# Redistribution of the routing set-up over VectorE, ScalarE and GpSimd, an earlier second transpose evacuation, and a VectorE path for the closing residual add

A Trainium2 kernel in raw Bass, reviewed for correctness before it was run.

## The reference

~~~python
import numpy as np
import jax
import jax.numpy as jnp
def _softmax(x, axis=-1):
    return jax.nn.softmax(x, axis=axis)
def _gelu(x):
    return jax.nn.gelu(x, approximate=True)
def _silu(x):
    return jax.nn.silu(x)
def _sigmoid(x):
    return jax.nn.sigmoid(x)
def _layernorm(x, axis=-1, eps=1e-05):
    m = jnp.mean(x, axis=axis, keepdims=True)
    v = jnp.var(x, axis=axis, keepdims=True)
    return (x - m) / jnp.sqrt(v + eps)
def _scatter_add(tgt, idx, src, axis=0):
    return tgt.at[idx].add(src)
def _segment_sum(src, seg, n):
    return jax.ops.segment_sum(src, seg, n)
kernel_name = 'mk_cond_resid_d1_seqx_r4_8e56b4'
def setup_inputs(seed: int=0):
    np.random.seed(seed)
    _w = jnp.asarray
    def _rec_inputs():
        import jax
        import jax.numpy as jnp
        _rk = jax.random.key(seed)
        x = -0.0003929 + 0.9999 * jax.random.normal(jax.random.fold_in(_rk, 1), (4, 512, 256), jnp.float32)
        _lenS = 512 - jax.random.randint(jax.random.fold_in(_rk, 7), (4,), 0, max(1, 512 // 4) + 1, jnp.int32)
        _lenS2 = 512 - jax.random.randint(jax.random.fold_in(_rk, 8), (4,), 0, max(1, 512 // 4) + 1, jnp.int32)
        itok_BxS_2_50255 = jax.random.randint(jax.random.fold_in(_rk, 11), (4, 512), 2, 12564, jnp.int32)
        cond_1024 = -0.00920427 + 1.00102 * jax.random.normal(jax.random.fold_in(_rk, 12), (4, 256), jnp.float32)
        return (x, itok_BxS_2_50255, cond_1024)
    x, itok_BxS_2_50255, cond_1024 = _rec_inputs()
    def _L0_cond_setup():
        import jax, jax.numpy as jnp
        import numpy as np
        HASH_PRIME = 5099
        MIN_CAPACITY = 4
        key = jax.random.key(seed)
        ks = jax.random.split(key, 8)
        B, T, D, F, E = (8, 512, 256, 512, 16)
        return {'x': jax.random.normal(ks[0], (B, T, D), dtype=jnp.float32), 'token_ids': jax.random.randint(ks[1], (B, T), 0, 50257, dtype=jnp.int32), 'shift_state': jax.random.normal(ks[2], (B, D), dtype=jnp.float32), 'time_maa_k': jax.random.uniform(ks[3], (D,), dtype=jnp.float32), 'time_maa_r': jax.random.uniform(ks[4], (D,), dtype=jnp.float32), 'w_recept': jax.random.normal(ks[5], (D, D), dtype=jnp.float32) * 0.02, 'w_key': jax.random.normal(ks[6], (E, D, F), dtype=jnp.float32) * 0.02, 'w_value': jax.random.normal(ks[7], (E, F, D), dtype=jnp.float32) * 0.02}
    _L0_cond_all = _L0_cond_setup()
    _L0_cond_in = {k: v for k, v in _L0_cond_all.items() if k in ('time_maa_k', 'time_maa_r', 'w_recept', 'w_key', 'w_value')}
    del _L0_cond_all
    return {'x': x, 'itok_BxS_2_50255': itok_BxS_2_50255, 'cond_1024': cond_1024, 'L0_cond_time_maa_k': _L0_cond_in['time_maa_k'], 'L0_cond_time_maa_r': _L0_cond_in['time_maa_r'], 'L0_cond_w_recept': _L0_cond_in['w_recept'], 'L0_cond_w_key': _L0_cond_in['w_key'], 'L0_cond_w_value': _L0_cond_in['w_value']}
def reference(x, itok_BxS_2_50255, cond_1024, L0_cond_time_maa_k, L0_cond_time_maa_r, L0_cond_w_recept, L0_cond_w_key, L0_cond_w_value):
    import jax
    import jax.numpy as jnp
    def _L0_cond_ref(x, token_ids, shift_state, time_maa_k, time_maa_r, w_recept, w_key, w_value):
        import jax, jax.numpy as jnp
        import numpy as np
        HASH_PRIME = 5099
        MIN_CAPACITY = 4
        B, T, D = x.shape
        E = w_key.shape[0]
        N = B * T
        C = max(MIN_CAPACITY, N // E)
        xprev = jnp.concatenate([shift_state[:, None, :], x[:, :-1]], axis=1)
        dxprev = xprev - x
        xk = x + dxprev * time_maa_k
        xr = x + dxprev * time_maa_r
        e_idx = token_ids.reshape(N).astype(jnp.int32) * HASH_PRIME % E
        onehot = (e_idx[:, None] == jnp.arange(E, dtype=jnp.int32)[None, :]).astype(jnp.int32)
        pos = jnp.take_along_axis(jnp.cumsum(onehot, axis=0), e_idx[:, None], axis=1)[:, 0] - 1
        keep = pos < C
        slot = jnp.where(keep, e_idx * C + pos, E * C)
        xk_flat = xk.reshape(N, D)
        buf = jnp.zeros((E * C + 1, D), dtype=x.dtype).at[slot].set(xk_flat)
        expert_in = buf[:E * C].reshape(E, C, D)
        h = jnp.square(jax.nn.relu(jnp.einsum('ecd,edf->ecf', expert_in, w_key)))
        expert_out = jnp.einsum('ecf,efd->ecd', h, w_value)
        out_pad = jnp.concatenate([expert_out.reshape(E * C, D), jnp.zeros((1, D), dtype=x.dtype)], axis=0)
        y = out_pad[slot].reshape(B, T, D)
        r = jax.nn.sigmoid(jnp.einsum('btd,ed->bte', xr, w_recept))
        return r * y
    x = x + _L0_cond_ref(x, itok_BxS_2_50255, cond_1024, L0_cond_time_maa_k, L0_cond_time_maa_r, L0_cond_w_recept, L0_cond_w_key, L0_cond_w_value)
    return x
_drawn_inputs = setup_inputs
def setup_inputs(seed=0):
    import zlib
    import numpy as np
    out = dict(_drawn_inputs(seed))
    spreads = {}
    factors = {'cond_1024': 8.0,
     'L0_cond_time_maa_k': 5.961,
     'L0_cond_time_maa_r': 8.0,
     'L0_cond_w_recept': 8.0,
     'L0_cond_w_key': 3.406,
     'L0_cond_w_value': 3.107}
    for name, (base, spread) in spreads.items():
        noise = np.random.default_rng([zlib.crc32(name.encode()), seed]).standard_normal(out[name].shape)
        drawn = base * np.exp(spread * noise) if base else spread * noise
        out[name] = jnp.asarray(drawn.astype(out[name].dtype))
    for name, factor in factors.items():
        out[name] = (out[name] * factor).astype(out[name].dtype)
    return out
~~~

## The kernel before

This version passed the check below.

~~~python
from contextlib import ExitStack
import concourse.bass as bass
from concourse import mybir
P = 128
HASH_PRIME = 5099
ALU = mybir.AluOpType
ACT = mybir.ActivationFunctionType
AX_X = mybir.AxisListType.X
F32 = mybir.dt.float32
F32R = mybir.dt.float32r
BF16 = mybir.dt.bfloat16
I32 = mybir.dt.int32
U32 = mybir.dt.uint32
SLOTS = 4
def build(nc, x, pairs, ids, consts, weights, out):
    B, T, D = x.shape
    N = B * T
    E = weights.shape[0]
    DK = D // P
    F = weights.shape[2] // (2 * DK)
    FK = F // P
    C = N // E
    K = N // P
    assert C == P and DK == 2 and E == 16 and FK == 4 and K == 16
    NO_ROW = 2 * N
    ROUNDS = E // SLOTS
    out_rows = out.rearrange("b t d -> (b t) d")
    with ExitStack() as ctx:
        def sb(name, shape, dt=F32):
            return ctx.enter_context(nc.sbuf_tensor(name, shape, dt))
        def psum(name, cols):
            return ctx.enter_context(nc.psum_tensor(name, [P, cols], F32))
        def sem(name):
            return ctx.enter_context(nc.semaphore(name))
        tok = sb("tok", [P, K], I32)
        tok_low = sb("tok_low", [P, K], I32)
        etab3 = sb("etab3", [P, E, K], I32)
        etab = sb("etab", [P, E, K], I32)
        not_first = sb("not_first", [P, E, K], BF16)
        k_plus1 = sb("k_plus1", [P, E, K], BF16)
        p_times_k = sb("p_times_k", [P, 1])
        slot_no = sb("slot_no", [P, C], BF16)
        earlier = sb("earlier", [P, P])
        ident = sb("ident", [P, P])
        onehot = sb("onehot", [P, E, K], BF16)
        running = sb("running", [P, E, K])
        ranked = sb("ranked", [P, E, K])
        ranked_own = sb("ranked_own", [P, E, K])
        rank = sb("rank", [P, K])
        in_slot = sb("in_slot", [P, K, C], BF16)
        base_val = sb("base_val", [P, K, E], BF16)
        k_val = sb("k_val", [P, K, E], BF16)
        empty_far = sb("empty_far", [P, E])
        gather_idx = sb("gather_idx", [P, E + 2], I32)
        scatter_idx = sb("scatter_idx", [P, E], I32)
        act_warm = sb("act_warm", [P, 1])
        cst = sb("cst", [P, DK * D + 2 * DK])
        wt = [sb(f"wt{s}", [P, 2 * DK * F]) for s in range(SLOTS)]
        pair = [sb(f"pair{s}", [P, 2 * D]) for s in range(SLOTS)]
        resid = [sb(f"resid{s}", [P, D]) for s in range(SLOTS)]
        orow = [sb(f"orow{s}", [P, D]) for s in range(SLOTS)]
        gcur = [sb(f"gcur{s}", [P, 1], I32) for s in range(SLOTS)]
        scur = [sb(f"scur{s}", [P, 1], I32) for s in range(SLOTS)]
        dx = [sb(f"dx{s}", [P, D]) for s in range(2)]
        xT = [sb(f"xT{s}", [P, DK * C]) for s in range(2)]
        xkT = [sb(f"xkT{s}", [P, DK * C]) for s in range(2)]
        xrT = [sb(f"xrT{s}", [P, DK * C]) for s in range(2)]
        relu = sb("relu", [P, FK * C])
        hT = sb("hT", [P, FK * C])
        w_rT_hi, w_rT_lo = (sb(f"w_rT_{x}", [P, DK * D], F32R) for x in ("hi", "lo"))
        xrT_hi, xrT_lo = ([sb(f"xrT_{x}{s}", [P, DK * C], F32R) for s in range(2)] for x in ("hi", "lo"))
        w2_hi, w2_lo = ([sb(f"w2_{x}{s}", [P, FK * D], F32R) for s in range(2)] for x in ("hi", "lo"))
        hT_hi, hT_lo = ([sb(f"hT_{x}{s}", [P, FK * C], F32R) for s in range(2)] for x in ("hi", "lo"))
        gate = [sb(f"gate{s}", [P, D]) for s in range(2)]
        gated = [sb(f"gated{s}", [P, D]) for s in range(2)]
        ps_tr = [psum(f"ps_tr{s}", 2 * DK * C) for s in range(2)]
        ps_h = [psum(f"ps_h{s}", 512) for s in range(2)]
        ps_r = [psum(f"ps_r{s}", 512) for s in range(2)]
        ps_y = [psum(f"ps_y{s}", 512) for s in range(2)]
        ps_base = ps_r[0][:, 0:E]
        ps_list = ps_r[1][:, 0:E]
        w_rT = cst[:, 0:DK * D]
        maa_k = cst[:, DK * D:DK * D + DK]
        maa_r = cst[:, DK * D + DK:DK * D + 2 * DK]
        tok_in = sem("tok_in")
        const_in = sem("const_in")
        out_filled = sem("out_filled")
        act_warm_set = sem("act_warm_set")
        tables = sem("tables")
        route = sem("route")
        base_done = sem("base_done")
        slots_ready = sem("slots_ready")
        pool_slots_ready = sem("pool_slots_ready")
        values_done = sem("values_done")
        list_done = sem("list_done")
        w_in = [sem(f"w_in{s}") for s in range(SLOTS)]
        pair_in = [sem(f"pair_in{s}") for s in range(SLOTS)]
        scattered = [sem(f"scattered{s}") for s in range(SLOTS)]
        dx_done = sem("dx_done")
        tr_done = sem("tr_done")
        xT_done = sem("xT_done")
        xk_done = sem("xk_done")
        xr_done = sem("xr_done")
        h_done = sem("h_done")
        relu_done = sem("relu_done")
        sq_done = sem("sq_done")
        hT_hi_done = sem("hT_hi_done")
        hT_lo_done = sem("hT_lo_done")
        w_rT_hi_done = sem("w_rT_hi_done")
        w_rT_lo_done = sem("w_rT_lo_done")
        xr_hi_done = sem("xr_hi_done")
        xr_lo_done = sem("xr_lo_done")
        w2_hi_done = sem("w2_hi_done")
        w2_lo_done = sem("w2_lo_done")
        r_done = sem("r_done")
        gate_done = sem("gate_done")
        y_done = sem("y_done")
        gated_done = sem("gated_done")
        gcur_done = sem("gcur_done")
        added = sem("added")
        resid_done = sem("resid_done")
        POOL_SLOTS = [k for k in range(K) if k % 8 in (2, 5, 7)]
        WARM_ROUNDS, WARM = 2, 7
        R_ONEHOT, R_RUNNING, R_RANK, R_LISTS = 4, 5, 8, 11
        def rounds(eng, body):
            for u in range(SLOTS):
                body(u, u)
            with eng.Fori(1, ROUNDS - 1) as i:
                loop_round[0] = i
                for u in range(SLOTS):
                    body(i * SLOTS + u, u)
            for u in range(SLOTS):
                body((ROUNDS - 1) * SLOTS + u, u)
        loop_round = [None]
        def round_of(e):
            return e // SLOTS if isinstance(e, int) else loop_round[0]
        def at_least(e, n):
            return e >= n if isinstance(e, int) else True
        def before(e, n):
            return e < n if isinstance(e, int) else True
        def fill(eng, batches):
            for b in batches:
                eng.dma_start(out[b].rearrange("(a t) d -> a (t d)", a=32),
                              x[b].rearrange("(a t) d -> a (t d)", a=32)).then_inc(out_filled, 16)
        block = ctx.enter_context(nc.Block())
        @block.sync
        def _(sp):
            sp.dma_start(tok[:, :], ids.rearrange("(p k) -> p k", k=K)).then_inc(tok_in, 16)
            for e in range(SLOTS):
                if e == 2:
                    sp.wait_ge(pair_in[0], 16)
                sp.dma_start(wt[e][:, :], weights[e]).then_inc(w_in[e], 16)
            fill(sp, range(1, B))
            with sp.Fori(1, ROUNDS) as i:
                for u in range(SLOTS):
                    sp.wait_ge(hT_lo_done, i * SLOTS + (u - SLOTS + 1))
                    sp.dma_start(wt[u][:, :], weights[bass.ds(i * SLOTS + u, 1)].rearrange("a p n -> (a p) n")
                                 ).then_inc(w_in[u], 16)
        @block.gpsimd
        def _(pool):
            pool.iota(etab3[:, :, :], [[pow(HASH_PRIME, -1, E), E], [0, K]], channel_multiplier=0).then_inc(tables, 1)
            pool.memset(not_first[:, :, :], 1.0).then_inc(tables, 1)
            pool.memset(earlier[:, :], 1.0).then_inc(tables, 1)
            pool.wait_ge(tables, 3)
            pool.memset(not_first[:, :, 0:1], 0.0).then_inc(tables, 1)
            pool.affine_select(out=earlier[:, :], in_=earlier[:, :], compare_op=ALU.is_gt, fill=0.0, base=0,
                               pattern=[[1, P]], channel_multiplier=-1).then_inc(tables, 1)
            pool.iota(p_times_k[:, :], [[0, 1]], channel_multiplier=K,
                      allow_small_or_imprecise_dtypes=True).then_inc(tables, 1)
            pool.iota(k_plus1[:, :, :], [[0, E], [1, K]], base=1, channel_multiplier=0,
                      allow_small_or_imprecise_dtypes=True).then_inc(tables, 1)
            pool.iota(slot_no[:, :], [[1, C]], base=1, channel_multiplier=0,
                      allow_small_or_imprecise_dtypes=True).then_inc(tables, 1)
            pool.memset(ident[:, :], 0.0).then_inc(tables, 1)
            pool.wait_ge(tables, 9)
            pool.affine_select(out=ident[:, :], in_=ident[:, :], compare_op=ALU.not_equal, fill=1.0, base=0,
                               pattern=[[-1, P]], channel_multiplier=1).then_inc(tables, 1)
            pool.wait_ge(route, R_ONEHOT)
            pool.wait_ge(tables, 10)
            pool.tensor_scalar(base_val[:, :, :].rearrange("p k e -> p e k"), onehot[:, :, :],
                               p_times_k[:, 0:1], None, ALU.mult).then_inc(values_done, 1)
            pool.tensor_tensor(k_val[:, :, :].rearrange("p k e -> p e k"), onehot[:, :, :],
                               k_plus1[:, :, :], ALU.mult).then_inc(values_done, 1)
            pool.wait_ge(route, R_RANK)
            for k in POOL_SLOTS:
                pool.tensor_scalar(in_slot[:, k, :], slot_no[:, :], rank[:, k:k + 1], None,
                                   ALU.is_equal).then_inc(pool_slots_ready, 1)
            last_row = pool.to_reg(N - 1)
            def gather(idx, slot):
                pool.indirect_dma_start(pair[slot][:, :], None, pairs,
                                        bass.IndirectOffsetOnAxis(ap=idx.bitcast(U32), axis=0),
                                        bounds_check=last_row, oob_is_err=False).then_inc(pair_in[slot], 16)
            def difference(e, slot, nth):
                pool.wait_ge(pair_in[slot], nth * 16)
                pool.wait_ge(tr_done, e - 1)
                pool.tensor_tensor(dx[slot % 2][:, :], pair[slot][:, 0:D], pair[slot][:, D:2 * D],
                                   ALU.subtract).then_inc(dx_done, 1)
            pool.wait_ge(route, R_LISTS)
            for e in range(SLOTS):
                gather(gather_idx[:, e:e + 1], e)
            pool.wait_ge(resid_done, 1)
            pool.wait_ge(gcur_done, 1)
            gather(gcur[0][:, :], 0)
            def step(e, u):
                if before(e, E - SLOTS):
                    pool.wait_ge(resid_done, e + 2)
                if before(e, E - 3):
                    difference(e + 3, (u + 3) % SLOTS, round_of(e) + (u + 3) // SLOTS + 1)
                if before(e, E - SLOTS):
                    pool.wait_ge(route, R_LISTS)
                    pool.wait_ge(gcur_done, e + 2)
                    gather(gcur[(u + 1) % SLOTS][:, :], (u + 1) % SLOTS)
                pool.wait_ge(gated_done, e + 1)
                if at_least(e, SLOTS):
                    pool.wait_ge(scattered[u], round_of(e) * 16)
                pool.tensor_tensor(orow[u][:, :], resid[u][:, :], gated[u % 2][:, :],
                                   ALU.add).then_inc(added, 1)
                pool.wait_ge(out_filled, 16 * B)
                pool.wait_ge(added, e + 1)
                pool.indirect_dma_start(out_rows, bass.IndirectOffsetOnAxis(ap=scur[u][:, :].bitcast(U32), axis=0),
                                        orow[u][:, :], None, bounds_check=last_row,
                                        oob_is_err=False).then_inc(scattered[u], 16)
            rounds(pool, step)
            for u in range(SLOTS):
                pool.wait_ge(scattered[u], ROUNDS * 16)
        @block.scalar
        def _(act):
            act.dma_start(cst[:, :], consts).then_inc(const_in, 16)
            fill(act, range(1))
            act.wait_ge(act_warm_set, 1)
            nc.scalar.activation(act_warm[:, :], act_warm[:, :], ACT.Sigmoid)
            def copy_xT(e, par):
                act.wait_ge(tr_done, e + 1)
                nc.scalar.activation(xT[par][:, :], ps_tr[par][:, 0:DK * C], ACT.Copy).then_inc(xT_done, 1)
            def round_xr(e, par):
                act.wait_ge(xr_done, e + 1)
                nc.scalar.activation(xrT_hi[par][:, :], xrT[par][:, :], ACT.Copy).then_inc(xr_hi_done, 1)
            def round_w2(e, u, nth):
                act.wait_ge(w_in[u], nth * 16)
                if at_least(e, 2):
                    act.wait_ge(y_done, e - 1)
                nc.scalar.activation(w2_hi[u % 2][:, :], wt[u][:, DK * F:2 * DK * F],
                                     ACT.Copy).then_inc(w2_hi_done, 1)
            def step(e, u):
                par, ahead = u % 2, (u + 1) % 2
                act.wait_ge(h_done, e + 1)
                nc.scalar.activation(relu[:, :], ps_h[par][:, 0:FK * C], ACT.Relu).then_inc(relu_done, 1)
                if before(e, E - 1):
                    copy_xT(e + 1, ahead)
                act.wait_ge(relu_done, e + 1)
                if at_least(e, 1):
                    act.wait_ge(hT_lo_done, e)
                nc.scalar.activation(hT[:, :], relu[:, :], ACT.Square).then_inc(sq_done, 1)
                act.wait_ge(sq_done, e + 1)
                if at_least(e, 2):
                    act.wait_ge(y_done, e - 1)
                nc.scalar.activation(hT_hi[par][:, :], hT[:, :], ACT.Copy).then_inc(hT_hi_done, 1)
                if before(e, E - 1):
                    round_xr(e + 1, ahead)
                    if at_least(e, 1):
                        round_w2(e + 1, (u + 1) % SLOTS, round_of(e) + (u + 1) // SLOTS + 1)
                act.wait_ge(r_done, e + 1)
                nc.scalar.activation(gate[par][:, :], ps_r[par][:, 0:D], ACT.Sigmoid).then_inc(gate_done, 1)
            act.wait_ge(const_in, 16)
            nc.scalar.activation(w_rT_hi[:, :], w_rT, ACT.Copy).then_inc(w_rT_hi_done, 1)
            for e in range(2):
                round_w2(e, e, 1)
            copy_xT(0, 0)
            round_xr(0, 0)
            rounds(act, step)
        @block.vector
        def _(dve):
            n_route = [0]
            def link(ins):
                n_route[0] += 1
                ins.then_inc(route, 1)
            def linked():
                dve.wait_ge(route, n_route[0])
            link(nc.vector.memset(gather_idx[:, E:E + 2], NO_ROW))
            nc.vector.memset(act_warm[:, :], 0.0).then_inc(act_warm_set, 1)
            dve.wait_ge(tables, 1)
            link(nc.vector.tensor_scalar(etab[:, :, :], etab3[:, :, :], E - 1, None, ALU.bitwise_and))
            dve.wait_ge(tok_in, 16)
            link(nc.vector.tensor_scalar(tok_low[:, :], tok[:, :], E - 1, None, ALU.bitwise_and))
            linked()
            link(nc.vector.tensor_tensor(onehot[:, :, :], etab[:, :, :],
                                         tok_low[:, :].rearrange("p (a k) -> p a k", a=1).broadcast_to([P, E, K]),
                                         ALU.is_equal))
            linked()
            dve.wait_ge(tables, 10)
            link(nc.vector.tensor_tensor_scan(running[:, :, :].rearrange("p e k -> p (e k)"),
                                              not_first[:, :, :].rearrange("p e k -> p (e k)"),
                                              onehot[:, :, :].rearrange("p e k -> p (e k)"),
                                              0.0, ALU.mult, ALU.add))
            linked()
            dve.wait_ge(base_done, 1)
            link(nc.vector.tensor_tensor(ranked[:, :, :], running[:, :, :],
                                         ps_base.rearrange("p (e a) -> p e a", a=1).broadcast_to([P, E, K]), ALU.add))
            linked()
            link(nc.vector.tensor_tensor(ranked_own[:, :, :], ranked[:, :, :], onehot[:, :, :], ALU.mult))
            linked()
            link(nc.vector.reduce_sum(rank[:, :], ranked_own[:, :, :].rearrange("p e k -> p k e"), AX_X))
            linked()
            for k in range(K):
                if k not in POOL_SLOTS:
                    nc.vector.tensor_scalar(in_slot[:, k, :], slot_no[:, :], rank[:, k:k + 1], None,
                                            ALU.is_equal).then_inc(slots_ready, 1)
            dve.wait_ge(list_done, 1)
            link(nc.vector.tensor_scalar(gather_idx[:, 0:E], ps_list, -1.0, 0.0, ALU.add, ALU.max))
            link(nc.vector.tensor_scalar(empty_far[:, :], ps_list, 0.0, float(NO_ROW), ALU.is_equal, ALU.mult))
            linked()
            link(nc.vector.scalar_tensor_tensor(scatter_idx[:, :], ps_list, -1.0, empty_far[:, :],
                                                ALU.add, ALU.add))
            assert n_route[0] == R_LISTS, n_route
            def lerp(par, dst, maa, done):
                dxT = ps_tr[par][:, DK * C:2 * DK * C]
                for k in range(DK):
                    cols = slice(k * C, (k + 1) * C)
                    ins = nc.vector.scalar_tensor_tensor(dst[par][:, cols], dxT[:, cols], maa[:, k:k + 1],
                                                         xT[par][:, cols], ALU.mult, ALU.add)
                ins.then_inc(done, 1)
            def rest(dst, whole, hi, done):
                nc.vector.tensor_tensor(dst, whole, hi.bitcast(F32), ALU.subtract).then_inc(done, 1)
            def rest_xr(e, par):
                dve.wait_ge(xr_hi_done, e + 1)
                rest(xrT_lo[par][:, :], xrT[par][:, :], xrT_hi[par][:, :], xr_lo_done)
            def rest_h(e, par):
                dve.wait_ge(hT_hi_done, e + 1)
                rest(hT_lo[par][:, :], hT[:, :], hT_hi[par][:, :], hT_lo_done)
            def rest_w2(e, u):
                dve.wait_ge(w2_hi_done, e + 1)
                rest(w2_lo[u % 2][:, :], wt[u][:, DK * F:2 * DK * F], w2_hi[u % 2][:, :], w2_lo_done)
            def first_difference(e):
                dve.wait_ge(pair_in[e], 16)
                if e == 2:
                    dve.wait_ge(tr_done, 1)
                nc.vector.tensor_tensor(dx[e % 2][:, :], pair[e][:, 0:D], pair[e][:, D:2 * D],
                                        ALU.subtract).then_inc(dx_done, 1)
            def lerp_k(e, u):
                dve.wait_ge(xT_done, e + 1)
                lerp(u % 2, xkT, maa_k, xk_done)
            def lerp_r(e, u):
                lerp(u % 2, xrT, maa_r, xr_done)
                nc.vector.tensor_copy(resid[u][:, :], pair[u][:, D:2 * D]).then_inc(resid_done, 1)
            def lerps(e, u):
                lerp_k(e, u)
                lerp_r(e, u)
            def next_list(e, u):
                nc.vector.tensor_copy(gcur[u][:, :], gather_idx[:, bass.ds(e, 1)]).then_inc(gcur_done, 1)
            def close(e, u, i):
                if not (isinstance(i, int) and i == 0):
                    dve.wait_ge(scattered[u], i * 16)
                nc.vector.tensor_copy(scur[u][:, :], scatter_idx[:, bass.ds(e, 1)])
                if before(e, E - SLOTS):
                    next_list(e + SLOTS + 2, (u + 2) % SLOTS)
                if at_least(e, 2):
                    dve.wait_ge(added, e - 1)
                dve.wait_ge(gate_done, e + 1)
                dve.wait_ge(y_done, e + 1)
                nc.vector.tensor_tensor(gated[u % 2][:, :], gate[u % 2][:, :], ps_y[u % 2][:, 0:D],
                                        ALU.mult).then_inc(gated_done, 1)
            def step(e, u):
                close(e, u, round_of(e))
                if before(e, E - 1):
                    rest_h(e + 1, (u + 1) % 2)
                if before(e, E - 2):
                    rest_xr(e + 2, u % 2)
                    rest_w2(e + 2, (u + 2) % SLOTS)
                if before(e, E - 3):
                    lerps(e + 3, (u + 3) % SLOTS)
            dve.wait_ge(const_in, 16)
            dve.wait_ge(w_rT_hi_done, 1)
            rest(w_rT_lo[:, :], w_rT, w_rT_hi[:, :], w_rT_lo_done)
            rest_w2(0, 0)
            for ahead in range(2):
                next_list(SLOTS + ahead, ahead)
            first_difference(0)
            first_difference(1)
            lerps(0, 0)
            lerp_k(1, 1)
            rest_xr(0, 0)
            first_difference(2)
            lerp_r(1, 1)
            rest_h(0, 0)
            rest_w2(1, 1)
            rest_xr(1, 1)
            lerps(2, 2)
            rounds(dve, step)
        @block.tensor
        def _(pe):
            pe.wait_ge(tables, 10)
            pe.wait_ge(route, R_RUNNING)
            nc.tensor.matmul(ps_base, earlier[:, :], running[:, :, K - 1], start=True, stop=True).then_inc(base_done, 1)
            pe.wait_ge(values_done, 2)
            for k in range(K):
                n_pool = sum(j <= k for j in POOL_SLOTS)
                if k in POOL_SLOTS:
                    pe.wait_ge(pool_slots_ready, n_pool)
                else:
                    pe.wait_ge(slots_ready, k + 1 - n_pool)
                nc.tensor.matmul(ps_list, in_slot[:, k, :], base_val[:, k, :],
                                 start=(k == 0), stop=False)
                ins = nc.tensor.matmul(ps_list, in_slot[:, k, :], k_val[:, k, :],
                                       start=False, stop=(k == K - 1))
            ins.then_inc(list_done, 1)
            def transpose(e, u):
                pe.wait_ge(dx_done, e + 1)
                for j, src in enumerate((pair[u][:, D:2 * D], dx[u % 2][:, :])):
                    for k in range(DK):
                        c0 = (j * DK + k) * C
                        ins = nc.tensor.transpose(ps_tr[u % 2][:, c0:c0 + C], src[:, k * P:(k + 1) * P], ident[:, :])
                ins.then_inc(tr_done, 1)
            def first_product(e, u, nth):
                w1 = wt[u][:, 0:DK * F].rearrange("p (k f) -> p k f", k=DK)
                pe.wait_ge(w_in[u], nth * 16)
                pe.wait_ge(xk_done, e + 1)
                for f in range(FK):
                    for k in range(DK):
                        ins = nc.tensor.matmul(ps_h[u % 2][:, f * C:(f + 1) * C], w1[:, k, f * P:(f + 1) * P],
                                               xkT[u % 2][:, k * C:(k + 1) * C], start=(k == 0), stop=(k == DK - 1))
                ins.then_inc(h_done, 1)
            def receptance(e, par):
                if at_least(e, 2):
                    pe.wait_ge(gated_done, e - 1)
                parts = ((xrT_hi, w_rT_hi), (xrT_hi, w_rT_lo), (xrT_lo, w_rT_hi))
                for n, (a, b) in enumerate(parts):
                    if n == 0:
                        pe.wait_ge(xr_hi_done, e + 1)
                    if n == 2:
                        pe.wait_ge(xr_lo_done, e + 1)
                    for k in range(DK):
                        ins = nc.tensor.matmul(ps_r[par][:, 0:D], a[par][:, k * C:(k + 1) * C],
                                               b[:, k * D:(k + 1) * D], start=(n == k == 0),
                                               stop=(n == 2 and k == DK - 1))
                ins.then_inc(r_done, 1)
            def second_product(e, par):
                if at_least(e, 2):
                    pe.wait_ge(gated_done, e - 1)
                parts = ((hT_hi, w2_hi, hT_hi_done), (hT_hi, w2_lo, w2_lo_done), (hT_lo, w2_hi, hT_lo_done))
                for n, (a, b, ready) in enumerate(parts):
                    if n == 0:
                        pe.wait_ge(w2_hi_done, e + 1)
                    pe.wait_ge(ready, e + 1)
                    for f in range(FK):
                        ins = nc.tensor.matmul(ps_y[par][:, 0:D], a[par][:, f * C:(f + 1) * C],
                                               b[par][:, f * D:(f + 1) * D], start=(n == f == 0),
                                               stop=(n == 2 and f == FK - 1))
                ins.then_inc(y_done, 1)
            def step(e, u):
                second_product(e, u % 2)
                if before(e, E - 1):
                    receptance(e + 1, (u + 1) % 2)
                if before(e, E - 2):
                    first_product(e + 2, (u + 2) % SLOTS, round_of(e) + (u + 2) // SLOTS + 1)
                if before(e, E - 3):
                    transpose(e + 3, (u + 3) % SLOTS)
            def keep_warm(n):
                for _ in range(n):
                    nc.tensor.matmul(ps_y[1][:, :], in_slot[:, 0, :], in_slot[:, 0:4, :], start=True, stop=True)
            with pe.Fori(0, WARM_ROUNDS):
                keep_warm(WARM)
            transpose(0, 0)
            keep_warm(2)
            transpose(1, 1)
            first_product(0, 0, 1)
            first_product(1, 1, 1)
            pe.wait_ge(w_rT_hi_done, 1)
            pe.wait_ge(w_rT_lo_done, 1)
            receptance(0, 0)
            transpose(2, 2)
            rounds(pe, step)
def kernel(x, itok_BxS_2_50255, cond_1024, L0_cond_time_maa_k, L0_cond_time_maa_r, L0_cond_w_recept,
           L0_cond_w_key, L0_cond_w_value):
    import numpy as np
    import concourse.bacc as bacc
    from concourse.bass_utils import run_bass_kernel_spmd
    x, cond, ids = np.asarray(x), np.asarray(cond_1024), np.asarray(itok_BxS_2_50255)
    w_r, w_k, w_v = (np.asarray(a) for a in (L0_cond_w_recept, L0_cond_w_key, L0_cond_w_value))
    B, T, D = x.shape
    E, _, F = w_k.shape
    DK, FK = D // P, F // P
    xprev = np.concatenate([cond[:, None, :], x[:, :-1]], axis=1)
    pairs = np.ascontiguousarray(np.concatenate([xprev, x], axis=2).reshape(B * T, 2 * D))
    w1 = w_k.reshape(E, DK, P, F).transpose(0, 2, 1, 3).reshape(E, P, DK * F)
    w2 = w_v.reshape(E, FK, P, D).transpose(0, 2, 1, 3).reshape(E, P, FK * D)
    weights = np.ascontiguousarray(np.concatenate([w1, w2], axis=2))
    w_rT = w_r.T.reshape(DK, P, D).transpose(1, 0, 2).reshape(P, DK * D)
    maa = [np.asarray(a).reshape(DK, P).T for a in (L0_cond_time_maa_k, L0_cond_time_maa_r)]
    consts = np.ascontiguousarray(np.concatenate([w_rT, *maa], axis=1))
    arrays = {"x": np.ascontiguousarray(x), "pairs": pairs, "ids": np.ascontiguousarray(ids.reshape(-1)), "consts": consts, "weights": weights}
    nc = bacc.Bacc("TRN2", target_bir_lowering=False, num_devices=1)
    args = [nc.dram_tensor(n, a.shape, mybir.dt.from_np(a.dtype), kind="ExternalInput").ap()
            for n, a in arrays.items()]
    out = nc.dram_tensor("out", (B, T, D), F32, kind="ExternalOutput").ap()
    build(nc, *args, out)
    r = run_bass_kernel_spmd(nc, [arrays], core_ids=[0])
    return r.results[0]["out"]
~~~

## The change

The change shortens the head and the tail of the kernel. The two value tables, `base_val` and `k_val`, move from GpSimd to VectorE. The sixteen slot one-hots are split three ways, with ScalarE building its share as `relu(1 - (rank - slot)^2)`. ScalarE also evacuates the second expert's transpose before the main loop. VectorE does the last expert's residual add right after its gating product, which saves a hop to GpSimd at the end.

~~~diff
--- before.py
+++ after.py
@@ -46,8 +46,9 @@
         running = sb("running", [P, E, K])
         ranked = sb("ranked", [P, E, K])
         ranked_own = sb("ranked_own", [P, E, K])
         rank = sb("rank", [P, K])
+        slot_dist = sb("slot_dist", [P, 3, C])
         in_slot = sb("in_slot", [P, K, C], BF16)
         base_val = sb("base_val", [P, K, E], BF16)
         k_val = sb("k_val", [P, K, E], BF16)
         empty_far = sb("empty_far", [P, E])
@@ -90,9 +91,10 @@
         route = sem("route")
         base_done = sem("base_done")
         slots_ready = sem("slots_ready")
         pool_slots_ready = sem("pool_slots_ready")
-        values_done = sem("values_done")
+        act_slots_ready = sem("act_slots_ready")
+        slot_dist_done = sem("slot_dist_done")
         list_done = sem("list_done")
         w_in = [sem(f"w_in{s}") for s in range(SLOTS)]
         pair_in = [sem(f"pair_in{s}") for s in range(SLOTS)]
         scattered = [sem(f"scattered{s}") for s in range(SLOTS)]
@@ -118,11 +120,11 @@
         gated_done = sem("gated_done")
         gcur_done = sem("gcur_done")
         added = sem("added")
         resid_done = sem("resid_done")
-        POOL_SLOTS = [k for k in range(K) if k % 8 in (2, 5, 7)]
+        POOL_SLOTS, ACT_SLOTS = (4, 8, 13), (5, 10, 15)
         WARM_ROUNDS, WARM = 2, 7
-        R_ONEHOT, R_RUNNING, R_RANK, R_LISTS = 4, 5, 8, 11
+        R_RUNNING, R_VALUES, R_RANK, R_LISTS = 5, 6, 9, 12
         def rounds(eng, body):
             for u in range(SLOTS):
                 body(u, u)
             with eng.Fori(1, ROUNDS - 1) as i:
@@ -174,14 +176,8 @@
             pool.memset(ident[:, :], 0.0).then_inc(tables, 1)
             pool.wait_ge(tables, 9)
             pool.affine_select(out=ident[:, :], in_=ident[:, :], compare_op=ALU.not_equal, fill=1.0, base=0,
                                pattern=[[-1, P]], channel_multiplier=1).then_inc(tables, 1)
-            pool.wait_ge(route, R_ONEHOT)
-            pool.wait_ge(tables, 10)
-            pool.tensor_scalar(base_val[:, :, :].rearrange("p k e -> p e k"), onehot[:, :, :],
-                               p_times_k[:, 0:1], None, ALU.mult).then_inc(values_done, 1)
-            pool.tensor_tensor(k_val[:, :, :].rearrange("p k e -> p e k"), onehot[:, :, :],
-                               k_plus1[:, :, :], ALU.mult).then_inc(values_done, 1)
             pool.wait_ge(route, R_RANK)
             for k in POOL_SLOTS:
                 pool.tensor_scalar(in_slot[:, k, :], slot_no[:, :], rank[:, k:k + 1], None,
                                    ALU.is_equal).then_inc(pool_slots_ready, 1)
@@ -209,13 +205,14 @@
                 if before(e, E - SLOTS):
                     pool.wait_ge(route, R_LISTS)
                     pool.wait_ge(gcur_done, e + 2)
                     gather(gcur[(u + 1) % SLOTS][:, :], (u + 1) % SLOTS)
-                pool.wait_ge(gated_done, e + 1)
-                if at_least(e, SLOTS):
-                    pool.wait_ge(scattered[u], round_of(e) * 16)
-                pool.tensor_tensor(orow[u][:, :], resid[u][:, :], gated[u % 2][:, :],
-                                   ALU.add).then_inc(added, 1)
+                if before(e, E - 1):
+                    pool.wait_ge(gated_done, e + 1)
+                    if at_least(e, SLOTS):
+                        pool.wait_ge(scattered[u], round_of(e) * 16)
+                    pool.tensor_tensor(orow[u][:, :], resid[u][:, :], gated[u % 2][:, :],
+                                       ALU.add).then_inc(added, 1)
                 pool.wait_ge(out_filled, 16 * B)
                 pool.wait_ge(added, e + 1)
                 pool.indirect_dma_start(out_rows, bass.IndirectOffsetOnAxis(ap=scur[u][:, :].bitcast(U32), axis=0),
                                         orow[u][:, :], None, bounds_check=last_row,
@@ -244,9 +241,9 @@
             def step(e, u):
                 par, ahead = u % 2, (u + 1) % 2
                 act.wait_ge(h_done, e + 1)
                 nc.scalar.activation(relu[:, :], ps_h[par][:, 0:FK * C], ACT.Relu).then_inc(relu_done, 1)
-                if before(e, E - 1):
+                if at_least(e, 1) and before(e, E - 1):
                     copy_xT(e + 1, ahead)
                 act.wait_ge(relu_done, e + 1)
                 if at_least(e, 1):
                     act.wait_ge(hT_lo_done, e)
@@ -262,11 +259,19 @@
                 act.wait_ge(r_done, e + 1)
                 nc.scalar.activation(gate[par][:, :], ps_r[par][:, 0:D], ACT.Sigmoid).then_inc(gate_done, 1)
             act.wait_ge(const_in, 16)
             nc.scalar.activation(w_rT_hi[:, :], w_rT, ACT.Copy).then_inc(w_rT_hi_done, 1)
+            act.wait_ge(route, R_RANK)
+            for n, k in enumerate(ACT_SLOTS):
+                nc.scalar.activation(slot_dist[:, n, :], slot_no[:, :], ACT.Square, bias=rank[:, k:k + 1],
+                                     scale=-1.0).then_inc(slot_dist_done, 1)
+                act.wait_ge(slot_dist_done, n + 1)
+                nc.scalar.activation(in_slot[:, k, :], slot_dist[:, n, :], ACT.Relu, bias=1.0,
+                                     scale=-1.0).then_inc(act_slots_ready, 1)
             for e in range(2):
                 round_w2(e, e, 1)
             copy_xT(0, 0)
+            copy_xT(1, 1)
             round_xr(0, 0)
             rounds(act, step)
         @block.vector
         def _(dve):
@@ -292,8 +297,12 @@
                                               not_first[:, :, :].rearrange("p e k -> p (e k)"),
                                               onehot[:, :, :].rearrange("p e k -> p (e k)"),
                                               0.0, ALU.mult, ALU.add))
             linked()
+            nc.vector.tensor_scalar(base_val[:, :, :].rearrange("p k e -> p e k"), onehot[:, :, :],
+                                    p_times_k[:, 0:1], None, ALU.mult)
+            link(nc.vector.tensor_tensor(k_val[:, :, :].rearrange("p k e -> p e k"), onehot[:, :, :],
+                                         k_plus1[:, :, :], ALU.mult))
             dve.wait_ge(base_done, 1)
             link(nc.vector.tensor_tensor(ranked[:, :, :], running[:, :, :],
                                          ps_base.rearrange("p (e a) -> p e a", a=1).broadcast_to([P, E, K]), ALU.add))
             linked()
@@ -301,9 +310,9 @@
             linked()
             link(nc.vector.reduce_sum(rank[:, :], ranked_own[:, :, :].rearrange("p e k -> p k e"), AX_X))
             linked()
             for k in range(K):
-                if k not in POOL_SLOTS:
+                if k not in POOL_SLOTS + ACT_SLOTS:
                     nc.vector.tensor_scalar(in_slot[:, k, :], slot_no[:, :], rank[:, k:k + 1], None,
                                             ALU.is_equal).then_inc(slots_ready, 1)
             dve.wait_ge(list_done, 1)
             link(nc.vector.tensor_scalar(gather_idx[:, 0:E], ps_list, -1.0, 0.0, ALU.add, ALU.max))
@@ -358,8 +367,14 @@
                 dve.wait_ge(gate_done, e + 1)
                 dve.wait_ge(y_done, e + 1)
                 nc.vector.tensor_tensor(gated[u % 2][:, :], gate[u % 2][:, :], ps_y[u % 2][:, 0:D],
                                         ALU.mult).then_inc(gated_done, 1)
+            def last_residual():
+                u = (E - 1) % SLOTS
+                dve.wait_ge(gated_done, E)
+                dve.wait_ge(scattered[u], (ROUNDS - 1) * 16)
+                nc.vector.tensor_tensor(orow[u][:, :], resid[u][:, :], gated[u % 2][:, :],
+                                        ALU.add).then_inc(added, 1)
             def step(e, u):
                 close(e, u, round_of(e))
                 if before(e, E - 1):
                     rest_h(e + 1, (u + 1) % 2)
@@ -385,20 +400,23 @@
             rest_w2(1, 1)
             rest_xr(1, 1)
             lerps(2, 2)
             rounds(dve, step)
+            last_residual()
         @block.tensor
         def _(pe):
             pe.wait_ge(tables, 10)
             pe.wait_ge(route, R_RUNNING)
             nc.tensor.matmul(ps_base, earlier[:, :], running[:, :, K - 1], start=True, stop=True).then_inc(base_done, 1)
-            pe.wait_ge(values_done, 2)
+            pe.wait_ge(route, R_VALUES)
             for k in range(K):
-                n_pool = sum(j <= k for j in POOL_SLOTS)
+                n_pool, n_act = (sum(j <= k for j in share) for share in (POOL_SLOTS, ACT_SLOTS))
                 if k in POOL_SLOTS:
                     pe.wait_ge(pool_slots_ready, n_pool)
+                elif k in ACT_SLOTS:
+                    pe.wait_ge(act_slots_ready, n_act)
                 else:
-                    pe.wait_ge(slots_ready, k + 1 - n_pool)
+                    pe.wait_ge(slots_ready, k + 1 - n_pool - n_act)
                 nc.tensor.matmul(ps_list, in_slot[:, k, :], base_val[:, k, :],
                                  start=(k == 0), stop=False)
                 ins = nc.tensor.matmul(ps_list, in_slot[:, k, :], k_val[:, k, :],
                                        start=False, stop=(k == K - 1))
~~~

## The check

The check is the build for the chip, then a run in the instruction-level simulator with its race detector on. The run must end, and the outputs must be finite and agree with the reference within bounds. The ways it can end:

A. it passes
B. a data race: two accesses to the same memory (SBUF, PSUM or DRAM) that nothing orders, a PSUM bank conflict among them
C. a semaphore race: a wait that different increments can meet, or an increment or clear that is not ordered with a wait and can change what the wait sees
D. deadlock or hang: instructions wait on each other for ever, whether the build finds the cycle, the simulator stops, or the run times out
E. NaN or inf turns up in an output or on the way
F. wrong values: finite, but they differ from the reference by more than the check allows
G. a read of memory that was never written or still holds another tile's data, or an access out of bounds
H. the build refuses the kernel: no space, an operand or instruction that the hardware rules do not allow, or a check of the builder such as low-precision accumulation
I. the chip stops the program with an error

## The review, before the run

**Route counts.** The links are memset 1, etab 2, tok_low 3, onehot 4, scan 5, k_val 6, ranked 7, ranked_own 8, rank 9, then three list links to 12. `R_RUNNING, R_VALUES, R_RANK, R_LISTS = 5, 6, 9, 12` matches, and the assert agrees. `base_val` has no increment, but the later `k_val` on the same in-order engine covers it, as `lerp` already does. `values_done` and `R_ONEHOT` have no users left.

**Dropped Pool wait on `tables` 10.** Pool reads `slot_no` (8th increment) after its own `pool.wait_ge(tables, 9)`. `R_RANK` also implies VectorE's wait for 10, which covers ScalarE. Safe.

**Slot counts.** VectorE builds k = 0,1,2,3,6,7,9,11,12,14. `k + 1 - n_pool - n_act` gives 5 at k=6, 7 at k=9 and 10 at k=14, all correct. Pool and ScalarE shares count 1, 2, 3 on their own semaphores. `keep_warm` reads slots 0–3, after every list wait.

**ScalarE one-hot numerics.** `rank - slot` is an integer of magnitude at most 2047, and its square is below 2^24, so it is exact. `1 - d*d` under Relu is 1 at d=0 and 0 elsewhere. Each Relu waits on `slot_dist_done`. The immediate `bias=1.0` is new here; a refusal is unlikely.

**Value tables.** `p * 16` up to 2032 fits bf16 exactly, as before.

**Early `copy_xT(1, 1)`.** It needs `tr_done` 2, which needs only `first_difference(1)`. VectorE issues that before any wait on `xT_done`, so there is no cycle. `xT[1]` and `ps_tr[1]` are at first use. `ps_tr[0]` and `ps_tr[1]` fill separate banks. Step 0 skips its copy, so `xT_done` still advances once per expert. `copy_xT(2)` in step 1 stays behind `h_done` 2, hence behind `lerps(0, 0)`.

**`last_residual` data.** `gated_done` 16 covers `gated[1]` and the older `resid[3]` write. `scattered[3]` at 48 covers the scatters of experts 3, 7 and 11, so `orow[3]` is free. Pool's last scatter waits for `added` 16, which needs all sixteen increments.

**`added`, the least trusted place.** Pool now increments it for e = 0..14 and VectorE supplies one more. Pool uses it to order its own add before its scatter: `pool.wait_ge(added, e + 1)`. At e=14 this is a wait for 15, meant to be met by Pool's own add into `orow[2]`.

VectorE's increment must therefore come after Pool's 15th. The waits ahead of it do not establish that:
- `close(15)` runs `dve.wait_ge(added, e - 1)`, that is 14, which proves only add(13).
- `scattered[3]` at 48 proves only that the scatter of expert 11 landed.
- `gate_done` 16 and `y_done` 16 go back to PE waits of `gated_done` 14, and nothing there depends on Pool's add(14).
- `gated_done` 16 is VectorE's own increment.

So 14 Pool increments plus VectorE's one also make 15. Pool could then pass its wait and launch the scatter of `orow[2]` before add(14) completed. The Trainium skill (GPSIMD Engine Reference) says consecutive Pool instructions are no barrier between its cores, so this wait is needed.

In likely timing add(14) finishes first, because `y_done` 16 requires `rest_h(15)` and twelve more matmuls. The outputs would probably be right, but an ordering-based detector does not rely on timing.

The older shared counter shows the contrast. `dx_done` passes from VectorE to Pool, but Pool's first increment sits behind `resid_done` 2, issued after `first_difference(2)`. `added` has no such handover. A wait for `added` at E - 1 in `last_residual`, or a separate semaphore, would supply it.

**Space.** `slot_dist` adds 1536 bytes per partition and the net semaphore count rises by one; both fit easily.

Chances: A 22, B 6, C 65, D 1, E 0, F 1, G 1, H 3, I 1.

Forecast: C.

## The result

The version failed with a semaphore race.

~~~text
SemaphoreRace: DVE (I-872) increments semaphore 145:added from 15 to 16 and is not ordered after Pool (I-285)'s wait for it >= 15, which can be met by Pool (I-282) (incremented it to 15) and also by this update: on hardware the wait may pass after either.
~~~

## The repair

A later version passed the same check. Against the failing version:

~~~diff
--- before.py
+++ after.py
@@ -120,6 +120,7 @@
         gated_done = sem("gated_done")
         gcur_done = sem("gcur_done")
         added = sem("added")
+        last_added = sem("last_added")
         resid_done = sem("resid_done")
         POOL_SLOTS, ACT_SLOTS = (4, 8, 13), (5, 10, 15)
         WARM_ROUNDS, WARM = 2, 7
@@ -213,7 +214,10 @@
                     pool.tensor_tensor(orow[u][:, :], resid[u][:, :], gated[u % 2][:, :],
                                        ALU.add).then_inc(added, 1)
                 pool.wait_ge(out_filled, 16 * B)
-                pool.wait_ge(added, e + 1)
+                if before(e, E - 1):
+                    pool.wait_ge(added, e + 1)
+                else:
+                    pool.wait_ge(last_added, 1)
                 pool.indirect_dma_start(out_rows, bass.IndirectOffsetOnAxis(ap=scur[u][:, :].bitcast(U32), axis=0),
                                         orow[u][:, :], None, bounds_check=last_row,
                                         oob_is_err=False).then_inc(scattered[u], 16)
@@ -373,7 +377,7 @@
                 dve.wait_ge(gated_done, E)
                 dve.wait_ge(scattered[u], (ROUNDS - 1) * 16)
                 nc.vector.tensor_tensor(orow[u][:, :], resid[u][:, :], gated[u % 2][:, :],
-                                        ALU.add).then_inc(added, 1)
+                                        ALU.add).then_inc(last_added, 1)
             def step(e, u):
                 close(e, u, round_of(e))
                 if before(e, E - 1):
~~~

## Which parts matter

Each of these was run through the same check:

- only the part of the repair at lines 123 to 123 (from `resid_done = sem("resid_done")`) of the failing version: failed with a semaphore race, as before
- the repair without its part at lines 216 to 216 (from `pool.wait_ge(added, e + 1)`) of the failing version: deadlocked ("DeadlockException: Deadlock detected! / simulate(): machine quiescent with 5 timeline(s) still parked — deadlock: /   core 0 I-1472: parked on SemWait { wait: SyncWait { sync_type: semaphore, id: 97, ant_name: Some("barrier_Pool_Activation_PE_DVE_SP_release"), wait_mode: sem_ge_imm, wait_value: Some(1), wait_reg: None }, receive_overhead_ns: 4 }")
- the repair without its part at lines 376 to 376 (from `ALU.add).then_inc(added, 1)`) of the failing version: failed with a semaphore race, as before

## Why

**The fault.** Before the change, `added` had one incrementing engine. Pool's add for each expert raised it, and Pool's own `pool.wait_ge(added, e + 1)` then held the scatter of that row until the add had completed. The change puts Pool's add under `if before(e, E - 1):`, so Pool supplies increments 1 to 15. `last_residual` on VectorE supplies one more on the same semaphore through `.then_inc(added, 1)`. The wait was left as it was.

**The arithmetic.** At e = 14 Pool adds into `orow[2]`, makes the fifteenth Pool increment, then waits for 15. Fourteen Pool increments plus VectorE's one also make 15. The message gives these values: Pool I-282 raised `added` to 15, Pool I-285 waits for 15, and DVE I-872 raised it from 15 to 16. The run saw the harmless order. The checker objected because no wait enforces it.

**Why nothing enforces it.** The waits that `close(15)` and `last_residual` make before VectorE's increment are these:
- `close(15)` waits for `added` at 14, which proves only add(13).
- `scattered[3]` at 48 proves only that the scatters of experts 3, 7 and 11 landed.
- `gate_done` 16 and `y_done` 16 lead back to PE waits on `gated_done` 14, to work of PE, ScalarE and VectorE, and to earlier work of Pool such as `difference(15)`, never to Pool's add(14).
- `gated_done` 16 is VectorE's own.

Pool's add(14), meanwhile, sits behind the issue of scatter 13, which VectorE does not wait for. Its wait for `scattered[2]` at 48 gives no further delay, since `close(14)` on VectorE has already made the same wait. Suppose the issue of scatter 13 holds Pool while VectorE goes on. `added` then reaches 15 through VectorE. Pool issues add(14), its wait passes at once, and the scatter starts without any wait on that add.

**The repair.** VectorE's increment moves to `last_added`. At e = E - 1 Pool waits for `last_added` at 1, and for every other expert it still waits on `added`. `added` has one source again, so 15 can only mean that add(14) completed. `last_added` also has one source, so the last scatter follows VectorE's add. This restores the missing order; it does not merely quiet the check.

**The parts.**
- The declaration alone fails as before, because nothing uses the new semaphore.
- Without the new increment line, VectorE still raises `added`, and the same kind of race is reported.
- Without the new Pool wait, the run deadlocks. In code order, Pool's old wait is in its step for e = 15, after the skipped add. VectorE's increment is in `last_residual`, after `rounds(dve, step)`. That increment does not depend on Pool's last scatter and now goes to `last_added`. Pool therefore waits for `added` at 16 while only 15 increments exist. The printed line shows one timeline parked on the closing barrier; the wait for 16 is worked out from the code.

All three parts are needed together. The ScalarE slot one-hots, the moved value tables and the early `copy_xT(1, 1)` have nothing to do with it, since the repair leaves them alone and passes.

**Not settled.** A smaller cure may be `dve.wait_ge(added, E - 1)` in `last_residual` (not run). It orders VectorE's increment after Pool's fifteenth, though not after Pool's wait, which is how the message is worded. `dx_done` has that weaker form: Pool's increment to 4 follows VectorE's to 3 through `resid_done`, yet nothing orders it after PE's wait for 3, and the passing versions contain it. How likely the bad order is on a chip is not shown.

## On a chip

Whether it does harm on a chip if VectorE's increment comes early is not shown: the fear is that the scatter of `orow[2]` reads bytes that add(14) has not yet written, and that wrong rows reach `out`. This rests on the code's waits and on the Trainium skill (GPSIMD Engine Reference), which says that program order on Pool does not hold back a core until another core has finished the previous instruction. How often the timing would allow it is not shown.

## The review in hindsight

The review named the semaphore, the wait for 15 at e = 14 and the second source that can meet it, and chose the letter that came. The deciding step was listing the waits that `close(15)` and `last_residual` make ahead of VectorE's increment and asking what each proves about Pool: "`close(15)` runs `dve.wait_ge(added, e - 1)`, that is 14, which proves only add(13)." It did not stop at the reassuring count that the last scatter "needs all sixteen increments", which is true for 16 and says nothing of 15.

There is one flaw, in the remark on timing: "`y_done` 16 requires `rest_h(15)` and twelve more matmuls." The waits in `second_product` put only the last four of the twelve behind `hT_lo_done`; the first eight can run without `rest_h(15)`. The slack before the bad order is therefore smaller than that sentence suggests. The forecast did not depend on it.

Of its two suggested cures, the separate semaphore is the one that was run and passed. The wait for `added` at E - 1 is not run.

## What to carry to other kernels

When one step of a counted sequence moves to another engine, check every wait on the shared counter, not only the final one. For each threshold, ask whether the new engine's increment can stand in for one that the wait was meant to see, and look for a wait that orders the two sources. A separate semaphore for the moved step keeps the two sources out of one count, but the increment and the matching wait must move together: here, moving only the increment deadlocked and moving only the wait left the race.
